# GNN node update: layernorm, edge segment sum, two-layer MLP, residual

A Trainium2 kernel in Tile, and a series of changes to it. Each change is traced through the code, then its result is given.

The kernel walks 180 groups of edges (179 of 2304 and a tail of 84). VectorE compares shifted destinations with an iota to make one-hots, TensorE multiplies edge features by them into four PSUM accumulators, and VectorE adds each result into `aggT` at an offset loaded at run time. Between those steps 26 node blocks pass through layernorm statistics, a ReLU on ScalarE, a TensorE transpose, two matmul layers and a residual add. The `todo` lists give each call put in them a half-step, `tc.manual_schedule()` keeps that written order, and tile slots with generated semaphores order the engines. Destinations found outside their windows set `bad`, which sends the run through a slower general path under `tc.If`.

## The reference

~~~python
import numpy as np
import jax
import jax.numpy as jnp
def _softmax(x, axis=-1):
    return jax.nn.softmax(x, axis=axis)
def _gelu(x):
    return jax.nn.gelu(x, approximate=True)
def _silu(x):
    return jax.nn.silu(x)
def _sigmoid(x):
    return jax.nn.sigmoid(x)
def _layernorm(x, axis=-1, eps=1e-05):
    m = jnp.mean(x, axis=axis, keepdims=True)
    v = jnp.var(x, axis=axis, keepdims=True)
    return (x - m) / jnp.sqrt(v + eps)
def _scatter_add(tgt, idx, src, axis=0):
    return tgt.at[idx].add(src)
def _segment_sum(src, seg, n):
    return jax.ops.segment_sum(src, seg, n)
kernel_name = 'mk_gnn_preln_d1_gnn_r8_08bc4e'
def setup_inputs(seed: int=0):
    np.random.seed(seed)
    _w = jnp.asarray
    def _rec_inputs():
        import jax
        import jax.numpy as jnp
        _gk = jax.random.key(seed)
        x = -0.0003713 + 1 * jax.random.normal(jax.random.fold_in(_gk, 1), (12500, 128), jnp.float32)
        _s = jax.random.randint(jax.random.fold_in(_gk, 2), (200000,), 0, 12500, jnp.int32)
        _d = jax.random.randint(jax.random.fold_in(_gk, 3), (200000,), 0, 12500, jnp.int32)
        _loop = jnp.arange(12500, dtype=jnp.int32)
        src = jnp.concatenate([_s, _d, _loop])
        dst = jnp.concatenate([_d, _s, _loop])
        _o = jnp.argsort(dst, stable=True)
        src = src[_o]
        dst = dst[_o]
        edge_attr_48 = -4.21973e-05 + 0.999841 * jax.random.normal(jax.random.fold_in(_gk, 12), (412500, 48), jnp.float32)
        return (x, src, dst, edge_attr_48)
    x, src, dst, edge_attr_48 = _rec_inputs()
    def _L0_gnn_setup():
        import jax, jax.numpy as jnp
        import numpy as np
        N_NODES = 12500
        N_EDGES = 200000
        NODE_DIM = 128
        EDGE_DIM = 48
        GLOBAL_DIM = 64
        N_GRAPHS = 64
        HIDDEN = 256
        key = jax.random.key(seed)
        ks = jax.random.split(key, 9)
        nodes = jax.random.normal(ks[0], (N_NODES, NODE_DIM), dtype=jnp.float32)
        edges = jax.random.normal(ks[1], (N_EDGES, EDGE_DIM), dtype=jnp.float32)
        edge_index = jax.random.randint(ks[2], (2, N_EDGES), 0, N_NODES, dtype=jnp.int64)
        batch = jnp.sort(jax.random.randint(ks[3], (N_NODES,), 0, N_GRAPHS, dtype=jnp.int64))
        graph_globals = jax.random.normal(ks[4], (N_GRAPHS, GLOBAL_DIM), dtype=jnp.float32)
        in_dim = NODE_DIM + EDGE_DIM + GLOBAL_DIM
        s1 = 1.0 / np.sqrt(in_dim)
        s2 = 1.0 / np.sqrt(HIDDEN)
        W1 = jax.random.uniform(ks[5], (in_dim, HIDDEN), minval=-s1, maxval=s1, dtype=jnp.float32)
        b1 = jax.random.uniform(ks[6], (HIDDEN,), minval=-s1, maxval=s1, dtype=jnp.float32)
        W2 = jax.random.uniform(ks[7], (HIDDEN, NODE_DIM), minval=-s2, maxval=s2, dtype=jnp.float32)
        b2 = jax.random.uniform(ks[8], (NODE_DIM,), minval=-s2, maxval=s2, dtype=jnp.float32)
        return {'nodes': nodes, 'edges': edges, 'edge_index': edge_index, 'batch': batch, 'graph_globals': graph_globals, 'W1': W1, 'b1': b1, 'W2': W2, 'b2': b2}
    _L0_gnn_all = _L0_gnn_setup()
    _L0_gnn_in = {k: v for k, v in _L0_gnn_all.items() if k in ('graph_globals', 'W1', 'b1', 'W2', 'b2')}
    del _L0_gnn_all
    return {'x': x, 'src': src, 'dst': dst, 'edge_attr_48': edge_attr_48, 'L0_gnn_graph_globals': _L0_gnn_in['graph_globals'], 'L0_gnn_W1': _L0_gnn_in['W1'], 'L0_gnn_b1': _L0_gnn_in['b1'], 'L0_gnn_W2': _L0_gnn_in['W2'], 'L0_gnn_b2': _L0_gnn_in['b2']}
def reference(x, src, dst, edge_attr_48, L0_gnn_graph_globals, L0_gnn_W1, L0_gnn_b1, L0_gnn_W2, L0_gnn_b2):
    import jax
    import jax.numpy as jnp
    def _L0_gnn_ref(nodes, edges, edge_index, batch, graph_globals, W1, b1, W2, b2):
        import jax, jax.numpy as jnp
        import numpy as np
        N_NODES = 12500
        N_EDGES = 200000
        NODE_DIM = 128
        EDGE_DIM = 48
        GLOBAL_DIM = 64
        N_GRAPHS = 64
        HIDDEN = 256
        recv = edge_index[1]
        agg = jax.ops.segment_sum(edges, recv, num_segments=N_NODES)
        u = graph_globals[batch]
        x = jnp.concatenate([nodes, agg, u], axis=1)
        h = jax.nn.relu(x @ W1 + b1)
        return h @ W2 + b2
    edge_index = jnp.stack([src, dst])
    batch0 = jnp.zeros((12500,), jnp.int32)
    h = jnp.maximum(_layernorm(x, axis=-1), 0.0)
    x = x + _L0_gnn_ref(h, edge_attr_48, edge_index, batch0, L0_gnn_graph_globals, L0_gnn_W1, L0_gnn_b1, L0_gnn_W2, L0_gnn_b2)
    return x
_drawn_inputs = setup_inputs
def setup_inputs(seed=0):
    import zlib
    import numpy as np
    out = dict(_drawn_inputs(seed))
    spreads = {}
    factors = {'L0_gnn_b1': 4.149}
    for name, (base, spread) in spreads.items():
        noise = np.random.default_rng([zlib.crc32(name.encode()), seed]).standard_normal(out[name].shape)
        drawn = base * np.exp(spread * noise) if base else spread * noise
        out[name] = jnp.asarray(drawn.astype(out[name].dtype))
    for name, factor in factors.items():
        out[name] = (out[name] * factor).astype(out[name].dtype)
    return out
~~~

## The kernel

This version passes the check below.

~~~python
from contextlib import ExitStack
import concourse.bass as bass
import concourse.tile as tile
from concourse import mybir
from concourse.bass import ds
from concourse._compat import with_exitstack
F32 = mybir.dt.float32
I32 = mybir.dt.int32
AF = mybir.ActivationFunctionType
OP = mybir.AluOpType
AX = mybir.AxisListType
DVE = mybir.EngineType.DVE
PSUM = bass.MemoryType.PSUM
P = 128
EPS = 1e-5
@with_exitstack
def kernel_body(
    ctx: ExitStack,
    tc: tile.TileContext,
    x: bass.AP,
    dst: bass.AP,
    edge_attr: bass.AP,
    graph_globals: bass.AP,
    W1: bass.AP,
    b1: bass.AP,
    W2: bass.AP,
    b2: bass.AP,
    out: bass.AP,
):
    nc = tc.nc
    N, D = x.shape
    E, DE = edge_attr.shape
    G = graph_globals.shape[1]
    H = W1.shape[1]
    NH = H // P
    HI = 64
    K2 = HI + DE
    T = 6
    CE = P * T
    CG = 3
    GE = CG * CE
    W = 32
    BEFORE, STEP = 40, 24
    WG = STEP * (CG - 1) + W
    NCH = E // CE
    NGF = NCH // CG
    TAIL = E - NCH * CE
    assert NCH % CG == 0 and TAIL % T == 0 and 0 < TAIL
    TP = TAIL // T
    NG = NGF + 1
    PER = 11
    SPAN = GE * N * PER // E
    EACH = -(-SPAN // PER)
    NGP = -(-NG // PER) * PER
    HALF = GE * N // (2 * E)
    SLACK = 47
    def centre(g):
        return SPAN * (g // PER) + EACH * (g % PER) + HALF
    def low(g):
        return max(0, min(N - 1, centre(g) - SLACK))
    def high(g):
        return max(0, min(N - 1, centre(g) + SLACK))
    blocks = []
    n0 = 0
    if N % (4 * P):
        assert N % (4 * P) % 2 == 0 and N % (4 * P) <= 2 * P
        blocks.append((0, N % (4 * P) // 2, 2))
        n0 = N % (4 * P)
    while n0 < N:
        r = 4 if N - n0 > 4 * P else 2
        blocks.append((n0, P, r))
        n0 += r * P
    NBL = len(blocks)
    NS = NG // 2
    assert NG % 2 == 0
    ready = [max(g for g in range(NG) if low(g) - BEFORE < a + m * r) // 2 for a, m, r in blocks]
    parts = [(0, 30)]
    while parts[-1][0] + parts[-1][1] < NCH:
        c0 = parts[-1][0] + parts[-1][1]
        parts.append((c0, min(126, NCH - c0)))
    const = ctx.enter_context(tc.tile_pool(name="const", bufs=1))
    rel = const.tile([P, NCH, T], F32)
    relt = const.tile([P, T], F32)
    aggT = const.tile([DE, N + BEFORE + HI], F32)
    at_i = const.tile([1, NGP], I32)
    bad = const.tile([1, 1], I32)
    ident = const.tile([P, P], F32)
    iota = const.tile([P, HI], F32)
    ones = const.tile([P, 1], F32)
    eps = const.tile([P, 1], F32)
    over = const.tile([P, 1], F32)
    w1h = const.tile([D, H], F32)
    w1a = const.tile([P, H], F32)
    w1u = const.tile([G, H], F32)
    w2 = const.tile([P, NH, D], F32)
    b1_sb = const.tile([P, NH], F32)
    u = const.tile([G, 1], F32)
    b2_sb = const.tile([P, D], F32)
    bias = const.tile([P, NH], F32)
    def load_edges(e, c0, n):
        nc.sync.dma_start(
            e[:, :n], edge_attr[c0 * CE:(c0 + n) * CE].rearrange("(c p t) d -> p c (t d)", p=P, t=T))
    def load_tail(e):
        nc.sync.dma_start(e[:TP, 0], edge_attr[NCH * CE:E].rearrange("(p t) d -> p (t d)", t=T))
    def rows_of(ap, a, m, r):
        return ap[a:a + m * r].rearrange("(p r) d -> p (r d)", r=r)
    def by_rows(m):
        k = m - m % 16
        return [(0, k)] + ([(k, m)] if k < m else [])
    fast = ExitStack()
    with fast:
        ep = fast.enter_context(tc.tile_pool(name="edges", bufs=14))
        ohp = fast.enter_context(tc.tile_pool(name="oh", bufs=4))
        dp = fast.enter_context(tc.tile_pool(name="dst", bufs=2))
        xp = fast.enter_context(tc.tile_pool(name="x", bufs=4))
        mp = fast.enter_context(tc.tile_pool(name="mlp", bufs=2))
        ps_agg = fast.enter_context(tc.tile_pool(name="ps_agg", bufs=1, space=PSUM))
        ps_t = fast.enter_context(tc.tile_pool(name="ps_t", bufs=1, space=PSUM))
        ps_h = fast.enter_context(tc.tile_pool(name="ps_h", bufs=2, space=PSUM))
        ps_o = fast.enter_context(tc.tile_pool(name="ps_o", bufs=1, space=PSUM))
        one = fast.enter_context(tc.tile_pool(name="once", bufs=1))
        NACC = 4
        acc = [ps_agg.tile([P, 512], F32, name=f"ps{i}") for i in range(NACC)]
        NCK = 2 * len(parts) + 2
        chk = one.tile([P, NCK + 1], F32)
        offrow = one.tile([1, 126], F32)
        off = one.tile([126, 1], F32)
        mids = one.tile([1, NGP], I32)
        cen = one.tile([1, NGP], F32)
        dev = one.tile([1, NGP], F32)
        devc = one.tile([1, NGP], F32)
        edges, onehots, xs, scale, shift, xbs, ht, hids, pos, outs = ({} for _ in range(10))
        banks, dsts, reps = {}, {}, {}
        def load_dst(i, by):
            c0, rows = parts[i]
            di = dp.tile([126, CE], I32, name="di")
            md = dp.tile([126, 1], I32, name="md")
            nc.sync.dma_start(di[:rows], dst[c0 * CE:(c0 + rows) * CE].rearrange("(c e) -> c e", e=CE))
            with nc.allow_non_contiguous_dma(reason="one number a row"):
                by.dma_start(
                    md[:rows],
                    dst[c0 * CE:(c0 + rows) * CE].rearrange("(g e) -> g e", e=GE)[:, GE // 2:GE // 2 + 1]
                    .to_broadcast([rows // CG, CG]))
            dsts[i] = di, md
        def shift_dst(i):
            c0, rows = parts[i]
            di, md = dsts[i]
            sub = dp.tile([126, 1], F32, name="sub")
            nc.vector.tensor_tensor(sub[:rows], md[:rows], off[:rows], OP.add)
            df = dp.tile([126, CE], F32, name="df")
            nc.vector.tensor_scalar(df[:rows], di[:rows], sub[:rows], None, OP.subtract)
            dsts[i] = df
        def spread_dst(i, h):
            c0, rows = parts[i]
            dv = dsts[i].rearrange("c (p t) -> c t p", t=T)
            pool, name = (ps_o, "po") if h and not i else (ps_t, "pt")
            pt = pool.tile([P, 512], F32, name=name)
            for t in range(3):
                nc.tensor.transpose(pt[:, t * rows:(t + 1) * rows], dv[:rows, 3 * h + t, :], ident[:rows, :rows])
            nc.scalar.copy(
                rel[:, c0:c0 + rows, 3 * h:3 * h + 3].rearrange("p c t -> p t c"),
                pt[:, :3 * rows].rearrange("p (t c) -> p t c", t=3))
        def outside(v, n, m, col):
            sc = mp.tile([P, CE], F32, name="sc")
            nc.scalar.activation(sc[:n, :m], v, AF.Relu, scale=-1.0, accum_out=chk[:n, col:col + 1])
            nc.scalar.activation(sc[:n, :m], v, AF.Relu, bias=over[:n], accum_out=chk[:n, col + 1:col + 2])
        def check_dst(i):
            rows = parts[i][1]
            outside(dsts[i][:rows], rows, CE, 2 * i)
        def load(g):
            e = ep.tile([P, CG, T * DE], F32, name="e")
            if g < NGF:
                load_edges(e, g * CG, CG)
            else:
                load_tail(e)
            edges[g] = e
        def onehot(s):
            oh = ohp.tile([P, 2, CG * T, W], F32, name="oh")
            n = 2 * CG if 2 * s + 1 < NGF else CG
            def compare(to, k, m, r):
                nc.vector.tensor_tensor(
                    to, iota[:k, None, :W].to_broadcast([k, m, W]), r[:, :, None].to_broadcast([k, m, W]), OP.is_equal)
            compare(oh.rearrange("p g n w -> p (g n) w")[:, :n * T], P, n * T,
                    rel[:, 2 * s * CG:2 * s * CG + n, :].rearrange("p c t -> p (c t)"))
            if n == CG:
                compare(oh[:TP, 1, :T], TP, T, relt[:TP])
            onehots[s] = oh
        def aggregate(s, part):
            es, oh, ps = (edges[2 * s], edges[2 * s + 1]), onehots[s], acc[s % NACC]
            if part:
                del edges[2 * s], edges[2 * s + 1], onehots[s]
            for i in range(part * CG * T // 2, (part + 1) * CG * T // 2):
                c, t = i // T, i % T
                for h in range(2):
                    if 2 * s + h < NGF:
                        k, at, last = P, STEP * c, CG * T
                    else:
                        k, at, last = TP, STEP, T
                    if i < last:
                        nc.tensor.matmul(
                            ps[HI * h:HI * h + DE, at:at + W], es[h][:k, c, t * DE:(t + 1) * DE], oh[:k, h, i, :],
                            start=(i == 0), stop=(i == last - 1), skip_group_check=True)
        def add(s):
            for h in range(2):
                g = 2 * s + h
                _, v = nc.values_load_multi_w_load_instructions(
                    at_i[0:1, g:g + 1], engines=[DVE], min_val=low(g), max_val=high(g),
                    skip_runtime_bounds_check_because="clamped to these on the chip")
                a, w = (0, WG) if g < NGF else (STEP, W)
                to = aggT[:DE, ds(v[0] + a, w)]
                nc.vector.tensor_tensor(to, to, acc[s % NACC][HI * h:HI * h + DE, a:a + w], OP.add)
        def load_x(j):
            a, m, r = blocks[j]
            xt = xp.tile([P, 4, D], F32, name="xt")
            xv = xt.rearrange("p r d -> p (r d)")[:, :r * D]
            for p0, p1 in by_rows(m):
                nc.sync.dma_start(xv[p0:p1], rows_of(x, a + p0 * r, p1 - p0, r))
            xs[j] = xt
        def stats(j):
            a, m, r = blocks[j]
            st = mp.tile([P, 4, 6], F32, name="st")
            mv = mp.tile([P, 4, 2], F32, name="mv")
            for q in range(r):
                nc.vector.bn_stats(st[:m, q, :], xs[j][:m, q, :])
            for q in range(r):
                nc.vector.bn_aggr(mv[:m, q, :], st[:m, q, :])
            scale[j] = st, mv
        def root(j):
            a, m, r = blocks[j]
            st, mv = scale[j]
            sc = mp.tile([P, 4], F32, name="sc4")
            nc.scalar.activation(sc[:m, :r], mv[:m, :r, 1], AF.Sqrt, bias=eps[:m])
            scale[j] = sc, mv
        def factors(j):
            a, m, r = blocks[j]
            sc, mv = scale[j]
            sh = mp.tile([P, 4], F32, name="sh4")
            nc.vector.reciprocal(sc[:m, :r], sc[:m, :r])
            nc.vector.scalar_tensor_tensor(sh[:m, :r], mv[:m, :r, 0], -1.0, sc[:m, :r], OP.mult, OP.mult)
            scale[j], shift[j] = sc, sh
        def plus_b2(j):
            a, m, r = blocks[j]
            xb = mp.tile([P, 4, D], F32, name="xb", bufs=4)
            nc.gpsimd.tensor_tensor(xb[:m, :r], xs[j][:m, :r], b2_sb[:m, None, :].to_broadcast([m, r, D]), OP.add)
            xbs[j] = xb
        def normal(j):
            a, m, r = blocks[j]
            xn = mp.tile([P, 4, D], F32, name="xn")
            for q in range(r):
                nc.scalar.activation(xn[:m, q], xs[j][:m, q], AF.Relu,
                                     bias=shift[j][:m, q:q + 1], scale=scale[j][:m, q:q + 1])
            ht[j] = xn
        def turn(j):
            a, m, r = blocks[j]
            pt = ps_t.tile([P, 512], F32, name="pt")
            for q in range(r):
                nc.tensor.transpose(pt[:, q * m:(q + 1) * m], ht[j][:m, q], ident[:m, :m])
            ht[j] = pt
        def keep(j):
            a, m, r = blocks[j]
            hT = mp.tile([P, 4 * P], F32, name="hT")
            nc.scalar.copy(hT[:, :m * r].rearrange("d (p r) -> d r p", r=r),
                           ht[j][:, :m * r].rearrange("d (r p) -> d r p", r=r))
            ht[j] = hT
        def bank(j, h):
            n = blocks[j][1] * blocks[j][2]
            small = n <= 256
            if h == 0 or not small:
                banks[j] = ps_h.tile([P, 512], F32, name="ph")
            return n, small, banks[j][:, 256 * h * small:256 * h * small + n]
        def first_h(j):
            for h in range(NH):
                n, small, ph = bank(j, h)
                nc.tensor.matmul(ph, w1h[:, h * P:(h + 1) * P], ht[j][:, :n], start=(h == 0 or not small),
                                 stop=False, skip_group_check=True)
                hids[j, h] = ph
        def repeat(j):
            a, m, r = blocks[j]
            rp = mp.tile([P, 4 * P], F32, name="rp")
            nc.scalar.copy(rp[HI:K2, :m * r], aggT[:DE, BEFORE + a:BEFORE + a + m * r])
            reps[j] = rp
        def first_a(j):
            a, m, r = blocks[j]
            n = m * r
            two = j in reps
            for q in range(0, n, 256):
                w = min(256, n - q)
                for h in range(NH):
                    if h and two:
                        nc.tensor.matmul(hids[j, h][:, q:q + w], w1a[HI:K2, h * P:(h + 1) * P], reps[j][HI:K2, q:q + w],
                                         start=False, stop=True, skip_group_check=True)
                    else:
                        c = BEFORE + a + q
                        nc.tensor.matmul(hids[j, h][:, q:q + w], w1a[:DE, h * P:(h + 1) * P], aggT[:DE, c:c + w],
                                         start=False, stop=True, skip_group_check=True)
        def relu(j):
            a, m, r = blocks[j]
            hids[j] = mp.tile([P, NH, 4, P], F32, name="hid")
            for h in range(NH):
                nc.scalar.activation(hids[j][:, h, :r, :m], hids.pop((j, h)).rearrange("h (p r) -> h r p", r=r),
                                     AF.Relu, bias=bias[:, h:h + 1])
        def second(j):
            a, m, r = blocks[j]
            pos[j] = ps_o.tile([P, 512], F32, name="po").rearrange("p (r d) -> p r d", r=4)
            for q in range(r):
                for h in range(NH):
                    nc.tensor.matmul(pos[j][:m, q], hids[j][:, h, q, :m], w2[:, h], start=(h == 0), stop=(h == NH - 1))
        def result(j):
            a, m, r = blocks[j]
            ot = mp.tile([P, 4, D], F32, name="ot", bufs=3)
            nc.vector.tensor_tensor(ot[:m, :r], pos[j][:m, :r], xbs[j][:m, :r], OP.add)
            outs[j] = ot
        def store(j):
            a, m, r = blocks[j]
            ov = outs[j].rearrange("p r d -> p (r d)")[:, :r * D]
            for p0, p1 in by_rows(m):
                nc.sync.dma_start(rows_of(out, a + p0 * r, p1 - p0, r), ov[p0:p1])
        def load_weights():
            nc.gpsimd.dma_start(w1h, W1[0:D])
            nc.gpsimd.dma_start(w1a[0:DE], W1[D:D + DE])
            nc.gpsimd.dma_start(w1a[HI:K2], W1[D:D + DE])
            nc.gpsimd.dma_start(w1u, W1[D + DE:D + DE + G])
            with nc.allow_non_contiguous_dma(reason="a few hundred numbers, once"):
                nc.gpsimd.dma_start(b1_sb, b1.rearrange("(a p) -> p a", p=P))
                nc.gpsimd.dma_start(u, graph_globals[0:1].rearrange("a g -> g a"))
            nc.gpsimd.dma_start(w2, W2.rearrange("(a p) d -> p a d", p=P))
            nc.gpsimd.dma_start(b2_sb, b2[None, :].to_broadcast([P, D]))
        def bias_of_globals():
            pv = ps_o.tile([P, 512], F32, name="po")
            for h in range(NH):
                nc.tensor.matmul(pv[:, h:h + 1], w1u[:, h * P:(h + 1) * P], u, start=True, stop=True)
            nc.vector.tensor_tensor(bias, pv[:, :NH], b1_sb, OP.add)
        def places():
            mf = one.tile([1, NGP], F32)
            nc.vector.tensor_copy(mf, mids)
            nc.vector.tensor_tensor(dev, mf, cen, OP.subtract)
            nc.vector.tensor_scalar(devc, dev, float(-SLACK), float(SLACK), OP.max, OP.min)
            nc.vector.tensor_tensor(mf, devc, cen, OP.add)
            nc.vector.tensor_scalar(at_i, mf, 0.0, float(N - 1), OP.max, OP.min)
        def deviation():
            nc.vector.tensor_tensor(dev, dev, devc, OP.subtract)
            nc.vector.tensor_tensor(devc, dev, dev, OP.mult)
            nc.vector.tensor_reduce(chk[0:1, NCK:NCK + 1], devc[:, :NG], AX.X, OP.max)
        def tail_dst():
            di = one.tile([P, T], I32)
            md = one.tile([P, 1], I32)
            ta = NCH * CE
            with nc.allow_non_contiguous_dma(reason="84 numbers, once"):
                nc.sync.dma_start(di[:TP], dst[ta:E].rearrange("(p t) -> p t", t=T))
                nc.sync.dma_start(md[:TP], dst[None, ta + TAIL // 2:ta + TAIL // 2 + 1].to_broadcast([TP, 1]))
            sub = one.tile([P, 1], F32)
            nc.vector.tensor_scalar(sub[:TP], md[:TP], float(STEP - BEFORE), None, OP.add)
            nc.vector.tensor_scalar(relt[:TP], di[:TP], sub[:TP], None, OP.subtract)
            outside(relt[:TP], TP, T, 2 * len(parts))
        def verdict():
            worst = one.tile([P, 1], F32)
            nc.vector.tensor_reduce(worst, chk, AX.X, OP.max)
            pv = ps_t.tile([P, 512], F32, name="pt")
            nc.tensor.matmul(pv[0:1, :1], worst, ones, start=True, stop=True)
            nc.vector.tensor_scalar(bad, pv[0:1, :1], 0.0, 1.0, OP.max, OP.min)
        AHEAD = 10
        EARLY = 2
        with tc.manual_schedule():
            load_dst(0, nc.scalar)
            nc.gpsimd.memset(mids, 0)
            with nc.allow_non_contiguous_dma(reason="a number a group, once"):
                nc.scalar.dma_start(
                    mids[:, :NGF],
                    dst[:NGF * GE].rearrange("(a g e) -> a g e", a=1, e=GE)[:, :, GE // 2])
                nc.scalar.dma_start(
                    mids[:, NGF:NG], dst[None, NCH * CE + TAIL // 2:NCH * CE + TAIL // 2 + 1])
            nc.gpsimd.iota(offrow, pattern=[[0, 42], [STEP, CG]], base=-BEFORE, channel_multiplier=0,
                           allow_small_or_imprecise_dtypes=True)
            nc.gpsimd.memset(ones, 1.0)
            nc.gpsimd.memset(ident, 0.0)
            nc.gpsimd.affine_select(out=ident, in_=ident, compare_op=OP.not_equal, fill=1.0, base=0,
                                    pattern=[[-1, P]], channel_multiplier=1)
            nc.gpsimd.iota(iota, pattern=[[1, HI]], base=0, channel_multiplier=0,
                           allow_small_or_imprecise_dtypes=True)
            nc.gpsimd.iota(cen, pattern=[[SPAN, NGP // PER], [EACH, PER]], base=HALF, channel_multiplier=0,
                           allow_small_or_imprecise_dtypes=True)
            ZN = 16
            zw = -(-aggT.shape[1] // ZN)
            def zero(i):
                nc.gpsimd.memset(aggT[:, i * zw:min((i + 1) * zw, aggT.shape[1])], 0.0)
            zero(0)
            nc.gpsimd.memset(eps, EPS)
            nc.gpsimd.memset(over, float(1 - W))
            nc.gpsimd.memset(chk, 0.0)
            warm = one.tile([P, 1], F32)
            nc.scalar.activation(warm, eps, AF.Sqrt, bias=eps)
            for ps in acc:
                nc.vector.memset(ps[:, :WG], 0.0)
            pv = ps_o.tile([P, 512], F32, name="po")
            nc.tensor.matmul(pv[:126, :1], offrow, ones[0:1], start=True, stop=True)
            nc.vector.tensor_copy(off, pv[:126, :1])
            shift_dst(0)
            spread_dst(0, 0)
            spread_dst(0, 1)
            for g in range(4):
                load(g)
            load_x(0)
            for g in range(4, 6):
                load(g)
            load_dst(1, nc.sync)
            for g in range(6, 8):
                load(g)
            load_x(1)
            for g in range(8, AHEAD):
                load(g)
            for s in range(EARLY):
                onehot(s)
            places()
            load_weights()
            check_dst(0)
            todo = {}
            def at_half(h, f, *a):
                todo.setdefault(h, []).append((f, a))
            start = [r + 2 for r in ready]
            start[0] += 1
            at_half(2 * start[0] - 1, bias_of_globals)
            at_half(5, deviation)
            for i in range(1, len(parts)):
                need = parts[i][0] // (2 * CG)
                s0 = 2 * max(2, need - 7)
                if i > 1:
                    at_half(2 * max(1, need - 15), load_dst, i, nc.sync)
                at_half(s0, shift_dst, i)
                at_half(s0 + 1, spread_dst, i, 0)
                at_half(s0 + 2, spread_dst, i, 1)
                at_half(s0 + 3, check_dst, i)
            at_half(2 * NS - 40, tail_dst)
            at_half(2 * NS - 20, verdict)
            for i in range(1, ZN):
                at_half(max(4, 11 * i - 10), zero, i)
            for j in range(NBL):
                s = 2 * start[j]
                last = NBL - j if j >= NBL - 2 else 0
                n = s - (6, 8)[j] if j < 2 else s - 12
                if last:
                    n = 2 * start[NBL - 3] - 10 + 2 * (last % 2)
                if j > 1:
                    at_half(max(0, n - 10), load_x, j)
                at_half(n, stats, j)
                at_half(n + 2, root, j)
                at_half(n + 3, factors, j)
                at_half(n + 4, normal, j)
                at_half(n + 4, plus_b2, j)
                if not last:
                    t = min(2 * start[j - 1] + 5, s - 2) if j else s - 1
                    at_half(t, turn, j)
                    at_half(t, keep, j)
                    if blocks[j][2] == 4:
                        at_half(s, repeat, j)
                    at_half(s, first_h, j)
                    at_half(s, first_a, j)
                    at_half(s, relu, j)
                    at_half(s + 3, second, j)
                    at_half(s + 6, result, j)
                    at_half(s + 7, store, j)
            x1, x2, h = NBL - 2, NBL - 1, 2 * NS
            for g, f, j in ((h - 5, turn, x1), (h - 5, keep, x1), (h - 2, turn, x2), (h - 2, keep, x2),
                            (h - 1, first_h, x1), (h - 1, first_h, x2),
                            (h, first_a, x1), (h, relu, x1), (h + 2, first_a, x2), (h + 2, relu, x2),
                            (h + 2, second, x1), (h + 2, result, x1), (h + 2, store, x1),
                            (h + 2, second, x2), (h + 2, result, x2), (h + 2, store, x2)):
                at_half(g, f, j)
            for s in range(max(todo) // 2 + 1):
                for g in (2 * s + AHEAD, 2 * s + AHEAD + 1):
                    if g < NG:
                        load(g)
                for part in range(2):
                    for f, a in todo.get(2 * s + part, []):
                        f(*a)
                    if s < NS:
                        aggregate(s, part)
                if 0 < s <= NS:
                    add(s - 1)
                if s + EARLY < NS:
                    onehot(s + EARLY)
    isbad = nc.values_load(bad[0:1, 0:1], min_val=0, max_val=1,
                           skip_runtime_bounds_check_because="clamped to 0..1 on the chip")
    with tc.If(isbad >= 1):
        WA = HI
        BA = 100
        assert N % BA == 0
        with tc.tile_pool(name="any", bufs=1) as ap, tc.tile_pool(
            name="ps_any", bufs=1, space=PSUM
        ) as pp:
            lo_row = ap.tile([1, NCH + 1], I32, name="lo_row")
            hi_row = ap.tile([1, NCH + 1], I32, name="hi_row")
            nc.gpsimd.memset(aggT, 0.0)
            def limits(df, rows, c0):
                sp = ap.tile([P, 2], F32, name="sp")
                nc.vector.tensor_reduce(sp[:rows, 0:1], df, AX.X, OP.min)
                nc.vector.tensor_reduce(sp[:rows, 1:2], df, AX.X, OP.max)
                nc.vector.tensor_scalar(sp[:rows], sp[:rows], 0.0, float(N - 1), OP.max, OP.min)
                for s, row in ((0, lo_row), (1, hi_row)):
                    pr = pp.tile([1, P], F32, name="pr")
                    nc.tensor.transpose(pr[:, :rows], sp[:rows, s:s + 1], ident[:rows, :rows])
                    nc.vector.tensor_copy(row[:, c0:c0 + rows], pr[:, :rows])
                return sp
            for c0 in range(0, NCH, P):
                rows = min(P, NCH - c0)
                di = ap.tile([P, CE], I32, name="di2")
                nc.sync.dma_start(di[:rows], dst[c0 * CE:(c0 + rows) * CE].rearrange("(c e) -> c e", e=CE))
                df = ap.tile([P, CE], F32, name="df2")
                nc.vector.tensor_copy(df[:rows], di[:rows])
                sp = limits(df[:rows], rows, c0)
                nc.vector.tensor_scalar(df[:rows], df[:rows], sp[:rows, 0:1], None, OP.subtract)
                dv = df.rearrange("c (p t) -> c t p", t=T)
                for t in range(T):
                    pt = pp.tile([P, P], F32, name="pt2")
                    nc.tensor.transpose(pt[:, :rows], dv[:rows, t, :], ident[:rows, :rows])
                    nc.scalar.copy(rel[:, c0:c0 + rows, t], pt[:, :rows])
            ta = NCH * CE
            d1 = ap.tile([1, TAIL], I32, name="d1")
            nc.sync.dma_start(d1, dst[None, ta:E])
            f1 = ap.tile([1, TAIL], F32, name="f1")
            nc.vector.tensor_copy(f1, d1)
            sp = limits(f1, 1, NCH)
            nc.vector.tensor_scalar(f1, f1, sp[0:1, 0:1], None, OP.subtract)
            for t in range(T):
                pt = pp.tile([P, P], F32, name="pt2")
                nc.tensor.transpose(pt[:TP, :1], f1.rearrange("c (p t) -> c t p", t=T)[:, t, :], ident[:1, :1])
                nc.scalar.copy(relt[:TP, t:t + 1], pt[:TP, :1])
            def windows(e, r_view, c, k):
                lo, hi = [nc.values_load(row[0:1, c], min_val=0, max_val=N - 1,
                                         skip_runtime_bounds_check_because="clamped to 0..N-1 on the chip")
                          for row in (lo_row, hi_row)]
                r = ap.tile([P, T], F32, name="r")
                nc.vector.tensor_scalar(r[:k], r_view, float(WA), None, OP.add)
                with tc.For_i(lo, hi + 1, WA) as at:
                    at = nc.s_assert_within(at, 0, N - 1, skip_runtime_bounds_check_because="at most hi")
                    nc.vector.tensor_scalar(r[:k], r[:k], float(-WA), None, OP.add)
                    oh = ap.tile([P, T, WA], F32, name="oh2")
                    nc.vector.tensor_tensor(oh[:k], iota[:k, None, :].to_broadcast([k, T, WA]),
                                            r[:k, :, None].to_broadcast([k, T, WA]), OP.is_equal)
                    ps = pp.tile([DE, WA], F32, name="ps2")
                    for t in range(T):
                        nc.tensor.matmul(ps, e[:k, t * DE:(t + 1) * DE], oh[:k, t, :],
                                         start=(t == 0), stop=(t == T - 1))
                    to = aggT[:DE, ds(at + BEFORE, WA)]
                    nc.vector.tensor_tensor(to, to, ps, OP.add)
            with tc.For_i(0, NCH, 1) as c:
                e = ap.tile([P, T * DE], F32, name="e2")
                nc.sync.dma_start(e, edge_attr[ds(c * CE, CE)].rearrange("(p t) d -> p (t d)", t=T))
                windows(e, rel[:, ds(c, 1), :].rearrange("p c t -> p (c t)"), ds(c, 1), P)
            e = ap.tile([P, 1, T * DE], F32, name="e3")
            load_tail(e)
            windows(e[:, 0], relt[:TP], slice(NCH, NCH + 1), TP)
            with tc.For_i(0, N, BA) as a:
                xt = ap.tile([P, D], F32, name="xt2")
                nc.sync.dma_start(xt[:BA], x[ds(a, BA)])
                st = ap.tile([P, 6], F32, name="st2")
                mv = ap.tile([P, 2], F32, name="mv2")
                sc = ap.tile([P, 1], F32, name="sc2")
                sh = ap.tile([P, 1], F32, name="sh2")
                nc.vector.bn_stats(st[:BA], xt[:BA])
                nc.vector.bn_aggr(mv[:BA], st[:BA])
                nc.scalar.activation(sc[:BA], mv[:BA, 1:2], AF.Sqrt, bias=eps[:BA])
                nc.vector.reciprocal(sc[:BA], sc[:BA])
                nc.vector.scalar_tensor_tensor(sh[:BA], mv[:BA, 0:1], -1.0, sc[:BA], OP.mult, OP.mult)
                xn = ap.tile([P, D], F32, name="xn2")
                nc.scalar.activation(xn[:BA], xt[:BA], AF.Relu, bias=sh[:BA], scale=sc[:BA])
                pt = pp.tile([P, P], F32, name="pt2")
                nc.tensor.transpose(pt[:, :BA], xn[:BA], ident[:BA, :BA])
                hT = ap.tile([P, BA], F32, name="hT2")
                nc.scalar.copy(hT, pt[:, :BA])
                ag = ap.tile([P, BA], F32, name="ag2")
                nc.vector.tensor_copy(ag[:DE], aggT[:, ds(a + BEFORE, BA)])
                hid = ap.tile([P, NH, BA], F32, name="hid2")
                for h in range(NH):
                    ph = pp.tile([P, BA], F32, name="ph2")
                    nc.tensor.matmul(ph, w1h[:, h * P:(h + 1) * P], hT, start=True, stop=False)
                    nc.tensor.matmul(ph, w1a[:DE, h * P:(h + 1) * P], ag[:DE], start=False, stop=True)
                    nc.scalar.activation(hid[:, h], ph, AF.Relu, bias=bias[:, h:h + 1])
                po = pp.tile([P, D], F32, name="po2")
                for h in range(NH):
                    nc.tensor.matmul(po[:BA], hid[:, h], w2[:, h], start=(h == 0), stop=(h == NH - 1))
                ot = ap.tile([P, D], F32, name="ot2")
                nc.vector.tensor_tensor(ot[:BA], po[:BA], xt[:BA], OP.add)
                nc.vector.tensor_tensor(ot[:BA], ot[:BA], b2_sb[:BA], OP.add)
                nc.sync.dma_start(out[ds(a, BA)], ot[:BA])
_INS = ["x", "dst", "edge_attr_48", "L0_gnn_graph_globals", "L0_gnn_W1", "L0_gnn_b1", "L0_gnn_W2", "L0_gnn_b2"]
_OUTS = [((12500, 128), "float32")]
def kernel(**inputs):
    import numpy as _np
    import concourse.bacc as _bacc
    import concourse.tile as _tile
    from concourse import mybir as _mybir
    from concourse.bass_utils import run_bass_kernel_spmd as _run
    nc = _bacc.Bacc("TRN2", target_bir_lowering=False, num_devices=1)
    arrays, args = {}, []
    for name in _INS:
        a = _np.ascontiguousarray(inputs[name])
        arrays[f"in_{name}_dram"] = a
        args.append(nc.dram_tensor(f"in_{name}_dram", a.shape, _mybir.dt.from_np(a.dtype), kind="ExternalInput").ap())
    for i, (shape, dtype) in enumerate(_OUTS):
        dt = _mybir.dt.from_np(_np.dtype(dtype))
        args.append(nc.dram_tensor(f"out_{i}_dram", shape, dt, kind="ExternalOutput").ap())
    with _tile.TileContext(nc) as tc:
        kernel_body(tc, *args)
    r = _run(nc, [arrays], core_ids=[0])
    got = tuple(r.results[0][f"out_{i}_dram"] for i in range(len(_OUTS)))
    return got[0]
~~~

## The check

Each version is built for the chip and then run in the instruction-level simulator with its race detector on. The run must end, and the outputs must be finite and agree with the reference within bounds. A version can fail by a data race (a PSUM bank conflict among them), a semaphore race, a deadlock, NaN or inf, wrong values, a read of memory that it has not written, or a refusal by the build. The simulator fills memory that was never written with NaN and refuses most reads of bytes that still belong to an earlier tile. Tile gives a tile its slot at its first write; tiles of one tag take their slots in the order in which the code first writes them, while other ready work may be reordered; a deadlock over slots is found when the kernel is built.

## Change 1, to the kernel above

~~~diff
--- before.py
+++ after.py
@@ -355,7 +355,7 @@
         def verdict():
             worst = one.tile([P, 1], F32)
             nc.vector.tensor_reduce(worst, chk, AX.X, OP.max)
-            pv = ps_t.tile([P, 512], F32, name="pt")
+            pv = ps_o.tile([P, 512], F32, name="po")
             nc.tensor.matmul(pv[0:1, :1], worst, ones, start=True, stop=True)
             nc.vector.tensor_scalar(bad, pv[0:1, :1], 0.0, 1.0, OP.max, OP.min)
         AHEAD = 10
~~~

The change makes `verdict` take its one-column PSUM tile from `ps_o` under the tag `po` instead of from `ps_t` under `pt`. Two things are to be checked: whether no block's `po` tile is between its `second` and its `result` when `verdict` is issued at half `2 * NS - 20`, and whether the next `second` writes `po` only after `bad` has been computed from `pv`.

`at_half(2 * NS - 20, verdict)` with `NS` = 90 puts `verdict` at half 160. Block 20 ends at node 10452, and the last group with `low(g) - BEFORE` below that is 150, so `ready` is 75, `start` is 77 and `s` is 154. Its `second` runs at half 157 and its `result` at half 160. `verdict` is registered before the loop over `NBL`, so `todo[160]` calls it ahead of `result(20)`, while block 20's `po` tile holds the only slot of `ps_o` (`bufs=1`).

Under `with tc.manual_schedule():` each engine keeps the written order. The matmul into `pv[0:1, :1]` waits for that slot. The VectorE instruction that writes `bad` waits for the matmul. `result(20)`, whose read would free the slot, stands behind it on VectorE, and the circle is closed.

`second(21)`, at half 163, follows `pv` in tag order but is never reached. GpSimd runs on: blocks 20 to 23 fill the four `xb` slots that only `result` frees, and `plus_b2(24)` at half 170 waits too.

Verdict: it deadlocks.

Result: the version deadlocked.

~~~text
DeadlockException: Deadlock detected!
Tile xb_5895 (needed by I-5896, InstTensorTensor from kernel.py::244) is waiting for a slot of tag 'xb' (without tag= or offset=, a tile's tag is its name) of pool 'mlp' (bufs=4); all of that tag's slots are held by xb_5080, xb_5276, xb_5555, xb_5833.
Tile po_5532 (needed by I-5533, InstMatmult from kernel.py::359) is waiting for a slot of tag 'po' (without tag= or offset=, a tile's tag is its name) of pool 'ps_o' (bufs=1); all of that tag's slots are held by po_5425.
If the tiles on a line above must be live at the same time, raise bufs= for their tag or give some of them another tag.
  line 602, in kernel: with _tile.TileContext(nc) as tc:
~~~

## Change 2, to the kernel above

~~~diff
--- before.py
+++ after.py
@@ -141,6 +141,7 @@
                     md[:rows],
                     dst[c0 * CE:(c0 + rows) * CE].rearrange("(g e) -> g e", e=GE)[:, GE // 2:GE // 2 + 1]
                     .to_broadcast([rows // CG, CG]))
+            nc.sync.dma_start(di[:rows], dst[c0 * CE:(c0 + rows) * CE].rearrange("(c e) -> c e", e=CE))
             dsts[i] = di, md
         def shift_dst(i):
             c0, rows = parts[i]
@@ -153,8 +154,7 @@
         def spread_dst(i, h):
             c0, rows = parts[i]
             dv = dsts[i].rearrange("c (p t) -> c t p", t=T)
-            pool, name = (ps_o, "po") if h and not i else (ps_t, "pt")
-            pt = pool.tile([P, 512], F32, name=name)
+            pt = ps_t.tile([P, 512], F32, name="pt")
             for t in range(3):
                 nc.tensor.transpose(pt[:, t * rows:(t + 1) * rows], dv[:rows, 3 * h + t, :], ident[:rows, :rows])
             nc.scalar.copy(
~~~

The change adds a second load of the same `dst` rows into `di` at the end of `load_dst`, and makes `spread_dst` always take its PSUM tile from `ps_t`. Two things are to be checked: whether both writes of `di` are ordered with each other and before the read in `shift_dst`, and whether the transposes of `spread_dst(0, 1)` wait for the copy out of the previous `pt`.

`load_dst` now writes `di[:rows]` twice from `nc.sync`, with identical source rows. The Trainium skill's page "DMA: Bandwidth & Descriptors" says that one queue does not order two DMAs, so the queue alone is not enough. Both writes go to the same tile, however, and the generated semaphores cover write after write: the second DMA waits for the first one's full count. The first waits for nothing later, so the queue moves on. `shift_dst` reads `di[:rows]` after both in the code and waits for both. The tile keeps the slot of its first write, one of two, so the repeat costs no slot.

`spread_dst(0, 0)` writes 3 × 30 = 90 columns of `pt`, and `nc.scalar.copy` moves them into `rel`. `ps_t` has `bufs=1`, so the first transpose of `spread_dst(0, 1)` waits for that copy. The copy is written earlier on ScalarE and needs only the first three transposes, so no circle forms. Parts of 126 rows use 378 of 512 columns.

Verdict: it passes the check.

Result: the version passed the check.

## Change 3, to the kernel above

~~~diff
--- before.py
+++ after.py
@@ -187,8 +187,6 @@
             onehots[s] = oh
         def aggregate(s, part):
             es, oh, ps = (edges[2 * s], edges[2 * s + 1]), onehots[s], acc[s % NACC]
-            if part:
-                del edges[2 * s], edges[2 * s + 1], onehots[s]
             for i in range(part * CG * T // 2, (part + 1) * CG * T // 2):
                 c, t = i // T, i % T
                 for h in range(2):
@@ -447,7 +445,7 @@
                 at_half(n + 4, normal, j)
                 at_half(n + 4, plus_b2, j)
                 if not last:
-                    t = min(2 * start[j - 1] + 5, s - 2) if j else s - 1
+                    t = 2 * start[j - 1] + 5 if j else s - 1
                     at_half(t, turn, j)
                     at_half(t, keep, j)
                     if blocks[j][2] == 4:
~~~

The change keeps the entries of `edges` and `onehots` after `aggregate` has used them, and removes the `s - 2` cap on the half at which `turn` and `keep` run. Two things are to be checked: whether the slots of `e` and `oh` are released independently of those dictionary entries, and whether `turn` and `keep` of every block are still issued before its `first_h` reads `ht[j]`.

`load(g)` stores each key of `edges` once, and `onehot(s)` each key of `onehots` once, so a kept entry is neither overwritten nor read again. A slot's release is generated from the recorded accessors of its tile, not from Python references. At step s, `load` reaches group 2s + 11. Its slot among the 14 of `e` comes from group 2s - 3, last read by `aggregate(s - 2, 1)`. `oh` has four slots and runs two steps ahead.

`start` is 4, 7, 11, 14, 18, 22, 25 for the first blocks and, from block 1 to block 23, rises by 11 every three blocks, so neighbours up to block 23 lie 3 or 4 steps apart. Hence `2 * start[j - 1] + 5` is `s - 1` or `s - 3`, before `first_h` at `s`. For blocks 2 to 23 `normal` runs at `s - 8`, and at half 10 for block 1, before `turn` at 13; block 0 keeps `s - 1`. `turn` and `keep` are appended together, so the single `pt` slot is freed at once. `xn` has two slots: for j up to 21, block j + 2 writes its tile at least 14 - 8 = 6 halves after `s`, when `turn(j)` has read the first. Blocks 22 and 23 lie 4 steps after their neighbours, so their `turn` stays at `s - 3`, the half it had before the change.

Verdict: it passes the check.

Result: the version passed the check.
